# Position and bias moved from a selector matmul to a vector add, transpose items reordered, tail-head attention output merged per pair

A Trainium2 kernel in raw Bass, reviewed for correctness before it was run.

## The reference

~~~python
import numpy as np
import jax
import jax.numpy as jnp
def _softmax(x, axis=-1):
    return jax.nn.softmax(x, axis=axis)
def _gelu(x):
    return jax.nn.gelu(x, approximate=True)
def _silu(x):
    return jax.nn.silu(x)
def _sigmoid(x):
    return jax.nn.sigmoid(x)
def _layernorm(x, axis=-1, eps=1e-05):
    m = jnp.mean(x, axis=axis, keepdims=True)
    v = jnp.var(x, axis=axis, keepdims=True)
    return (x - m) / jnp.sqrt(v + eps)
def _scatter_add(tgt, idx, src, axis=0):
    return tgt.at[idx].add(src)
def _segment_sum(src, seg, n):
    return jax.ops.segment_sum(src, seg, n)
kernel_name = 'mk_vit_tower_postln_d1_tok_img768_r4_ac5911'
def setup_inputs(seed: int=0):
    np.random.seed(seed)
    _w = jnp.asarray
    def _rec_inputs():
        import jax
        import jax.numpy as jnp
        _rk = jax.random.key(seed)
        x = -0.00040386 + 0.999972 * jax.random.normal(jax.random.fold_in(_rk, 1), (32, 64, 64, 3), jnp.float32)
        return x
    x = _rec_inputs()
    def _L0_tok_setup():
        import jax, jax.numpy as jnp
        import numpy as np
        IMG = 64
        PATCH = 16
        C = 3
        D = 192
        NP_ = (IMG // PATCH) ** 2
        B = 64
        def _patchify(x):
            Bn, H, Wd, Cn = x.shape
            hp, wp = (H // PATCH, Wd // PATCH)
            x = x.reshape(Bn, hp, PATCH, wp, PATCH, Cn)
            x = x.transpose(0, 1, 3, 2, 4, 5)
            return x.reshape(Bn, hp * wp, PATCH * PATCH * Cn)
        key = jax.random.key(seed)
        k1, k2, k3 = jax.random.split(key, 3)
        x = jax.random.normal(k1, (B, IMG, IMG, C), dtype=jnp.float32)
        patch_dim = C * PATCH * PATCH
        W = jax.random.normal(k2, (patch_dim, D), dtype=jnp.float32) / np.sqrt(patch_dim)
        b = jnp.zeros((D,), dtype=jnp.float32)
        pos_emb = jax.random.normal(k3, (NP_, D), dtype=jnp.float32) * 0.02
        return {'x': x, 'W': W, 'b': b, 'pos_emb': pos_emb}
    _L0_tok_all = _L0_tok_setup()
    _L0_tok_in = {k: v for k, v in _L0_tok_all.items() if k in ('W', 'b', 'pos_emb')}
    del _L0_tok_all
    def _L0_attn_setup():
        import jax, jax.numpy as jnp
        import numpy as np
        SEQ, BATCH, EMBED = (512, 4, 192)
        NUM_HEADS = 12
        HEAD_DIM = EMBED // NUM_HEADS
        SCALING = HEAD_DIM ** (-0.5)
        key = jax.random.key(seed)
        ks = jax.random.split(key, 9)
        std = 0.02
        d = {'x': jax.random.normal(ks[0], (SEQ, BATCH, EMBED), dtype=jnp.float32)}
        for i, n in enumerate(['q', 'k', 'v', 'out']):
            d[f'W{n}'] = jax.random.normal(ks[1 + 2 * i], (EMBED, EMBED), dtype=jnp.float32) * std
            d[f'b{n}'] = jax.random.normal(ks[2 + 2 * i], (EMBED,), dtype=jnp.float32) * std
        return d
    _L0_attn_all = _L0_attn_setup()
    _L0_attn_in = {k: v for k, v in _L0_attn_all.items() if k in ('Wq', 'bq', 'Wk', 'bk', 'Wv', 'bv', 'Wout', 'bout')}
    del _L0_attn_all
    def _L0_ffn_setup():
        import jax, jax.numpy as jnp
        import numpy as np
        E = 8
        K = 2
        D = 192
        I = 768
        B, S = (2, 512)
        key = jax.random.key(seed)
        ks = jax.random.split(key, 8)
        x = jax.random.normal(ks[0], (B, S, D), dtype=jnp.float32)
        W1 = jax.random.normal(ks[1], (E, D, I), dtype=jnp.float32) * 0.02
        b1 = jnp.zeros((E, I), dtype=jnp.float32)
        W2 = jax.random.normal(ks[2], (E, I, D), dtype=jnp.float32) * 0.02
        b2 = jnp.zeros((E, D), dtype=jnp.float32)
        Wr = jax.random.normal(ks[3], (D, E), dtype=jnp.float32) * 0.02
        br = jnp.zeros((E,), dtype=jnp.float32)
        return {'x': x, 'W1': W1, 'b1': b1, 'W2': W2, 'b2': b2, 'Wr': Wr, 'br': br}
    _L0_ffn_all = _L0_ffn_setup()
    _L0_ffn_in = {k: v for k, v in _L0_ffn_all.items() if k in ('W1', 'b1', 'W2', 'b2', 'Wr', 'br')}
    del _L0_ffn_all
    return {'x': x, 'L0_tok_W': _L0_tok_in['W'], 'L0_tok_b': _L0_tok_in['b'], 'L0_tok_pos_emb': _L0_tok_in['pos_emb'], 'L0_attn_Wq': _L0_attn_in['Wq'], 'L0_attn_bq': _L0_attn_in['bq'], 'L0_attn_Wk': _L0_attn_in['Wk'], 'L0_attn_bk': _L0_attn_in['bk'], 'L0_attn_Wv': _L0_attn_in['Wv'], 'L0_attn_bv': _L0_attn_in['bv'], 'L0_attn_Wout': _L0_attn_in['Wout'], 'L0_attn_bout': _L0_attn_in['bout'], 'L0_ffn_W1': _L0_ffn_in['W1'], 'L0_ffn_b1': _L0_ffn_in['b1'], 'L0_ffn_W2': _L0_ffn_in['W2'], 'L0_ffn_b2': _L0_ffn_in['b2'], 'L0_ffn_Wr': _L0_ffn_in['Wr'], 'L0_ffn_br': _L0_ffn_in['br']}
def reference(x, L0_tok_W, L0_tok_b, L0_tok_pos_emb, L0_attn_Wq, L0_attn_bq, L0_attn_Wk, L0_attn_bk, L0_attn_Wv, L0_attn_bv, L0_attn_Wout, L0_attn_bout, L0_ffn_W1, L0_ffn_b1, L0_ffn_W2, L0_ffn_b2, L0_ffn_Wr, L0_ffn_br):
    import jax
    import jax.numpy as jnp
    def _L0_tok_ref(x, W, b, pos_emb):
        import jax, jax.numpy as jnp
        import numpy as np
        IMG = 64
        PATCH = 16
        C = 3
        D = 192
        NP_ = (IMG // PATCH) ** 2
        B = 64
        def _patchify(x):
            Bn, H, Wd, Cn = x.shape
            hp, wp = (H // PATCH, Wd // PATCH)
            x = x.reshape(Bn, hp, PATCH, wp, PATCH, Cn)
            x = x.transpose(0, 1, 3, 2, 4, 5)
            return x.reshape(Bn, hp * wp, PATCH * PATCH * Cn)
        patches = _patchify(x)
        proj = jnp.einsum('bnd,de->bne', patches, W) + b
        return proj + pos_emb[None, :, :]
    def _L0_attn_ref(x, Wq, bq, Wk, bk, Wv, bv, Wout, bout):
        import jax, jax.numpy as jnp
        import numpy as np
        SEQ, BATCH, EMBED = (512, 4, 192)
        NUM_HEADS = 12
        HEAD_DIM = EMBED // NUM_HEADS
        SCALING = HEAD_DIM ** (-0.5)
        T, B, E = x.shape
        H, Dh = (NUM_HEADS, HEAD_DIM)
        q = (x @ Wq.T + bq) * SCALING
        k = x @ Wk.T + bk
        v = x @ Wv.T + bv
        q = q.reshape(T, B * H, Dh).transpose(1, 0, 2)
        k = k.reshape(T, B * H, Dh).transpose(1, 0, 2)
        v = v.reshape(T, B * H, Dh).transpose(1, 0, 2)
        scores = jnp.einsum('bqd,bkd->bqk', q, k)
        probs = jax.nn.softmax(scores.astype(jnp.float32), axis=-1).astype(scores.dtype)
        attn = jnp.einsum('bqk,bkd->bqd', probs, v)
        attn = attn.transpose(1, 0, 2).reshape(T, B, E)
        return attn @ Wout.T + bout
    def _L0_ffn_ref(x, W1, b1, W2, b2, Wr, br):
        import jax, jax.numpy as jnp
        import numpy as np
        E = 8
        K = 2
        D = 192
        I = 768
        B, S = (2, 512)
        Bv, Sv, Dv = x.shape
        xf = x.reshape(-1, Dv)
        logits = xf @ Wr + br
        gates = jax.nn.softmax(logits, axis=-1)
        top_g, top_i = jax.lax.top_k(gates, K)
        out = jnp.zeros_like(xf)
        for e in range(E):
            w_e = jnp.sum(top_g * (top_i == e), axis=-1)
            h = jax.nn.gelu(xf @ W1[e] + b1[e], approximate=False)
            y = h @ W2[e] + b2[e]
            out = out + w_e[:, None] * y
        return out.reshape(Bv, Sv, Dv)
    h = _L0_tok_ref(x, L0_tok_W, L0_tok_b, L0_tok_pos_emb)
    h = _layernorm(h + _L0_attn_ref(h, L0_attn_Wq, L0_attn_bq, L0_attn_Wk, L0_attn_bk, L0_attn_Wv, L0_attn_bv, L0_attn_Wout, L0_attn_bout), axis=-1)
    h = _layernorm(h + _L0_ffn_ref(h, L0_ffn_W1, L0_ffn_b1, L0_ffn_W2, L0_ffn_b2, L0_ffn_Wr, L0_ffn_br), axis=-1)
    return h
_drawn_inputs = setup_inputs
def setup_inputs(seed=0):
    import zlib
    import numpy as np
    out = dict(_drawn_inputs(seed))
    spreads = {'L0_tok_b': (0.0, 0.1),
     'L0_ffn_b1': (0.0, 0.8),
     'L0_ffn_b2': (0.0, 0.309),
     'L0_ffn_br': (0.0, 0.331)}
    factors = {'L0_tok_pos_emb': 2.764,
     'L0_attn_Wq': 8.0,
     'L0_attn_bq': 8.0,
     'L0_attn_Wk': 8.0,
     'L0_attn_bk': 8.0,
     'L0_attn_Wv': 3.346,
     'L0_attn_bv': 8.0,
     'L0_attn_Wout': 3.262,
     'L0_ffn_W1': 2.774}
    for name, (base, spread) in spreads.items():
        noise = np.random.default_rng([zlib.crc32(name.encode()), seed]).standard_normal(out[name].shape)
        drawn = base * np.exp(spread * noise) if base else spread * noise
        out[name] = jnp.asarray(drawn.astype(out[name].dtype))
    for name, factor in factors.items():
        out[name] = (out[name] * factor).astype(out[name].dtype)
    return out
~~~

## The kernel before

This version passed the check below.

Parts that the change does not touch are left out, as marked.

~~~python
from contextlib import ExitStack
import concourse.bass as bass
from concourse import mybir
F32 = mybir.dt.float32
F32R = mybir.dt.float32r
U32 = mybir.dt.uint32
ALU = mybir.AluOpType
ACT = mybir.ActivationFunctionType
AX = mybir.AxisListType.X
P = 128
PATCH = 16
CHANNELS = 3
HEADS = 12
TOP_K = 2
LN_EPS = 1e-5
BANK = 512
WARM_START = 10
def build(nc, x, tok_w, tok_b, pos, wq, bq, wk, bk, wv, bv, wout, bout, w1, b1, w2, b2, wr, br, out):
    IMGS, SIDE = x.shape[0], x.shape[1]
    E = tok_w.shape[1]
    NP = SIDE // PATCH
    PATCHES = NP * NP
    TOKENS = IMGS * PATCHES
    PATCH_DIM = PATCH * PATCH * CHANNELS
    RUN = PATCH * CHANNELS
    KC = PATCH_DIM // P
    HD = E // HEADS
    EH = E // 2
    PAIR = 2 * HD
    RT = P // PAIR
    EA, EB = P, E - P
    EXPERTS, HID = w1.shape[0], w1.shape[2]
    HT = HID // P
    HALF = TOKENS // 2
    SCALE = float(HD) ** -0.5
    AS = NP * 2 * IMGS
    BS = AS // 2
    SC = AS + BS
    SLOTS = SC // IMGS
    assert NP * IMGS == P and KC * P == PATCH_DIM and 2 * EB == P and PAIR == IMGS and RT == NP
    assert HEADS * HD == E and EB == 2 * PAIR
    assert EXPERTS == 8 and TOKENS == BANK and NP == 4 and HT == 6
    W1A, W1B = slice(0, HID), slice(HID, 2 * HID)
    with ExitStack() as ctx:
        def sb(name, shape, dt=F32):
            return ctx.enter_context(nc.sbuf_tensor(name, shape, dt))
        def sem(name):
            return ctx.enter_context(nc.semaphore(name))
        low = ctx.enter_context(nc.psum_tensor("banks_0_3", [P, 4, BANK], F32))
        high = ctx.enter_context(nc.psum_tensor("banks_4_7", [P, 4, BANK], F32))
        bank = [(low if i < 4 else high)[:, i % 4, :] for i in range(8)]
        ident = sb("ident", [P, P])
        pos_sb = sb("pos_sb", [PATCHES + 1, E])
        pos_sel = sb("pos_sel", [PATCHES + 1, NP, NP, IMGS])
        w_nat = [sb(f"{n}_nat", [EH, 2, E]) for n in ("wq", "wk", "wv", "wout")]
        wT = [sb(f"{n}T", [EH, 2, E]) for n in ("wq", "wk", "wv")]
        woutT_a = sb("woutT_a", [EA, E])
        woutT_b = sb("woutT_b", [P, E])
        BROWS = EXPERTS * HT + 4
        QA, QB, KA, KB = range(EXPERTS * HT, BROWS)
# ... lines 61 to 65 left out
        b2_sb = sb("b2_sb", [EXPERTS, E])
        wr_a = sb("wr_a", [EA, EXPERTS])
        wr_b = sb("wr_b", [EB, EXPERTS])
        in_block = sb("in_block", [P, RT, 2])
        in_block2 = sb("in_block2", [P, 2, 2])
        is_head = sb("is_head", [P, 2])
        is_head_b = sb("is_head_b", [P, 1])
        eps = sb("eps", [P, 1])
        expert_no = sb("expert_no", [P, EXPERTS])
        h_tok = sb("h_tok", [P, NP, E])
        h_bout = sb("h_bout", [P, NP, E])
        hT = sb("hT", [EH, 2, TOKENS])
        row_max = sb("row_max", [P, RT, SLOTS])
        row_sum = sb("row_sum", [P, RT, SLOTS])
        row_inv = sb("row_inv", [P, RT, SLOTS])
        attnT_a = sb("attnT_a", [EA, TOKENS])
        attnT_b = sb("attnT_b", [P, TOKENS])
        y1 = sb("y1", [P, NP, E])
        stats = sb("stats", [P, NP, 6])
# ... lines 85 to 87 left out
        x1 = sb("x1", [P, NP, E])
        x1_tail = sb("x1_tail", [P, NP, 2, EB])
        xa = sb("xa", [P, TOKENS])
        xb = sb("xb", [P, TOKENS])
# ... lines 92 to 117 left out
        def stage(scope):
            return lambda name, shape: scope.enter_context(nc.sbuf_tensor(name, shape, F32))
# ... lines 120 to 125 left out
        with ExitStack() as attention:
# ... lines 127 to 136 left out
            v_raw = of("v_raw", [P, NP, E])
            v_tok = of("v_tok", [P, NP, E])
        RAW = 3
        h_raw = [sb(f"h_raw{i}", [P, TOKENS]) for i in range(RAW)]
# ... lines 141 to 145 left out
        tokw_in = [sem(f"tokw_in{i}") for i in range(2)]
        pos_in = sem("pos_in")
        small_in = sem("small_in")
        raw1_in = [sem(f"raw1_in{i}") for i in range(2)]
        raw2_in = [sem(f"raw2_in{i}") for i in range(2)]
        out_done = sem("out_done")
        pool_step = sem("pool_step")
        ident_ready = sem("ident_ready")
        pos_sel_ready = sem("pos_sel_ready")
        masks_ready = sem("masks_ready")
        tp_full = sem("tp_full")
        tp_act = sem("tp_act")
        tp_dve = sem("tp_dve")
        pack_ready = sem("pack_ready")
        h_done = sem("h_done")
        h_act = sem("h_act")
        h_dve = sem("h_dve")
        hb_ready = sem("hb_ready")
        qk_done = sem("qk_done")
        v_done = sem("v_done")
        q_ready = sem("q_ready")
        k_ready = sem("k_ready")
# ... lines 168 to 205 left out
        out_ready = sem("out_ready")
        x_src = x.rearrange("b (hp i) w c -> hp b (i w c)", hp=NP)
        x_half = xin.shape[1] // 2
        x_runs = xin[:, :].rearrange("p (s i wp r) -> p s wp i r", s=2, i=PATCH // 2, wp=NP)
        x_pack_runs = x_pack[:, :, :].rearrange("p wp (s i r) -> p s wp i r", s=2, i=PATCH // 2)
        tokw_src = tok_w.rearrange("(c p) e -> p c e", p=P)
        out_dst = out.rearrange("b (hp wp) e -> wp hp b e", hp=NP)
        w2_src = w2.rearrange("e (t p) d -> e p t d", p=P)
        pos_sel_v = pos_sel[:, :, :, :].rearrange("k w h b -> k w (h b)")
        T_X = [0, 1, 2, 5, 6, 7]
        T_WQ, T_WK, T_BIAS, T_WV, T_WOUT, T_H = 3, 4, 8, 9, 10, 11
        def wait_item_slot(pe, n):
            if n >= 4:
                pe.wait_ge(tp_dve if n % 2 else tp_act, (n - 4) // 2 + 1)
        def tile_bank(t, par):
            return (t + 2 * par) % 4
        ORDER = [("up", 0), ("up", 1), ("down", 0), ("up", 2), ("down", 1), ("up", 3), ("up", 4),
                 ("down", 2), ("up", 5), ("down", 3)]
        def by_patch(a):
            return a[:, :].rearrange("p (wp hp q) -> p hp wp q", wp=NP, hp=NP)
        block = ctx.enter_context(nc.Block())
        @block.sync
        def _(sp):
            for half in range(2):
                cols = slice(x_half * half, x_half * (half + 1))
                sp.dma_start(xin[:, cols], x_src[:, :, cols]) \
                    .then_inc(x_in[half], 16)
                chunks = slice(KC // 2 * half, KC // 2 * (half + 1))
                sp.dma_start(tokw_sb[:, chunks, :], tokw_src[:, chunks, :]).then_inc(tokw_in[half], 16)
            sp.dma_start(bias_rows[0:EXPERTS * HT, :],
                         b1.rearrange("e (t p) -> (e t) p", p=P)).then_inc(bias_in, 16)
            for row, src in ((QA, bq), (KA, bk)):
                src = src.unsqueeze(0)
                sp.dma_start(bias_rows[row:row + 1, :], src[:, 0:EA]).then_inc(bias_in, 16)
                sp.dma_start(bias_rows[row + 1:row + 2, :].rearrange("p (a e) -> p a e", a=2),
                             src[:, EA:E].unsqueeze(1).broadcast_to([1, 2, EB])) \
                    .then_inc(bias_in, 16)
            for n, w in ((2, wv), (3, wout)):
                sp.dma_start(w_nat[n][:, :, :], w.rearrange("(c p) e -> p c e", p=EH)) \
                    .then_inc(w_in[n], 16)
            def load_w1(e, slot):
                sp.dma_start(raw1[slot][:, W1A], w1[e, 0:EA, :]).then_inc(raw1_in[slot], 16)
                for half in range(2):
                    sp.dma_start(raw1[slot][EB * half:EB * (half + 1), W1B], w1[e, EA:E, :]) \
# ... lines 250 to 266 left out
            sp.wait_ge(out_done, 16 * NP)
        @block.gpsimd
        def _(pool):
            steps = [0]
            def chain(ins):
                steps[0] += 1
                ins.then_inc(pool_step, 1)
                pool.wait_ge(pool_step, steps[0])
            chain(nc.gpsimd.memset(ident[:, :], 0.0))
            nc.gpsimd.affine_select(out=ident[:, :], in_=ident[:, :], compare_op=ALU.not_equal,
                                    fill=1.0, base=0, pattern=[[-1, P]],
                                    channel_multiplier=1).then_inc(ident_ready, 1)
            pool.dma_start(pos_sb[0:PATCHES, :], pos).then_inc(pos_in, 16)
            pool.dma_start(pos_sb[PATCHES:PATCHES + 1, :], tok_b.unsqueeze(0)).then_inc(pos_in, 16)
            chain(nc.gpsimd.memset(pos_sel[:, :, :, :], 0.0))
            chain(nc.gpsimd.affine_select(out=pos_sel[:, :, :, :], in_=pos_sel[:, :, :, :],
                                          compare_op=ALU.not_equal, fill=1.0, base=0,
                                          pattern=[[-1, NP], [-NP, NP], [0, IMGS]],
                                          channel_multiplier=1))
            nc.gpsimd.affine_select(out=pos_sel[:, :, :, :], in_=pos_sel[:, :, :, :],
                                    compare_op=ALU.not_equal, fill=1.0, base=-PATCHES,
                                    pattern=[[0, NP], [0, NP], [0, IMGS]],
                                    channel_multiplier=1).then_inc(pos_sel_ready, 1)
            chain(nc.gpsimd.memset(in_block[:, :, :], 1.0))
            chain(nc.gpsimd.affine_select(out=in_block[:, :, :], in_=in_block[:, :, :],
                                          compare_op=ALU.is_ge, fill=0.0, base=0,
                                          pattern=[[-PAIR, RT], [-HD, 2]], channel_multiplier=1))
            chain(nc.gpsimd.affine_select(out=in_block[:, :, :], in_=in_block[:, :, :],
                                          compare_op=ALU.is_ge, fill=0.0, base=HD - 1,
                                          pattern=[[PAIR, RT], [HD, 2]], channel_multiplier=-1))
            chain(nc.gpsimd.tensor_tensor(in_block2[:, :, :], in_block[:, 0:2, :],
                                          in_block[:, 2:4, :], ALU.add))
            chain(nc.gpsimd.tensor_tensor(is_head[:, :], in_block2[:, 0, :], in_block2[:, 1, :],
                                          ALU.add))
            chain(nc.gpsimd.iota(expert_no[:, :], pattern=[[1, EXPERTS]], base=0,
                                 channel_multiplier=0, allow_small_or_imprecise_dtypes=True))
            nc.gpsimd.memset(eps[:, :], LN_EPS).then_inc(masks_ready, 1)
            pool.dma_start(bv_bc[:, :], bv.partition_broadcast(P)).then_inc(small_in, 16)
            pool.dma_start(bout_bc[:, :], bout.partition_broadcast(P)).then_inc(small_in, 16)
            pool.dma_start(br_bc[:, :], br.partition_broadcast(P)).then_inc(small_in, 16)
            pool.dma_start(b2_sb[:, :], b2).then_inc(small_in, 16)
            pool.dma_start(wr_a[:, :], wr[0:EA, :]).then_inc(small_in, 16)
            pool.dma_start(wr_b[:, :], wr[EA:E, :]).then_inc(small_in, 16)
            def split_w1(slot, e):
                pool.wait_ge(w1_hi_ready, e + 1)
                nc.gpsimd.tensor_tensor(w1_lo[slot][:, :], raw1[slot][:, W1A],
                                        w1_hi[slot][:, W1A].bitcast(F32), ALU.subtract) \
                    .then_inc(w1_lo_ready, 1)
                pool.wait_ge(w1_lo_ready, e * 2 + 1)
                tail = w1_hi[slot][EB:P, W1B]
                nc.gpsimd.tensor_tensor(tail, raw1[slot][EB:P, W1B], tail.bitcast(F32),
                                        ALU.subtract).then_inc(w1_lo_ready, 1)
                pool.wait_ge(w1_lo_ready, e * 2 + 2)
            def split_w2(slot, e):
                pool.wait_ge(w2_hi_ready, e + 1)
                nc.gpsimd.tensor_tensor(w2_s[slot][:, :, 1, :], raw2[slot][:, :, :],
                                        w2_s[slot][:, :, 0, :].bitcast(F32), ALU.subtract) \
                    .then_inc(w2_lo_ready, 1)
            pool.wait_ge(small_in, 16 * 6)
            pool.wait_ge(h_act, 2)
            pool.wait_ge(h_dve, 2)
            nc.gpsimd.tensor_tensor(h_bout[:, :, :], h_tok[:, :, :],
                                    bout_bc[:, :].unsqueeze(1).broadcast_to([P, NP, E]),
                                    ALU.add).then_inc(hb_ready, 1)
            split_w1(0, 0)
            pool.wait_ge(v_raw_ready, NP)
            nc.gpsimd.tensor_tensor(v_tok[:, :, :], v_raw[:, :, :],
                                    bv_bc[:, :].unsqueeze(1).broadcast_to([P, NP, E]),
                                    ALU.add).then_inc(v_ready, 1)
            for r in range(RT):
                pool.wait_ge(sinv, r + 1)
                nc.gpsimd.tensor_tensor(
                    prob[:, r, :].rearrange("p (a k) -> p a k", k=IMGS),
                    expd[:, r, :].rearrange("p (a k) -> p a k", k=IMGS),
                    row_inv[:, r, :].unsqueeze(2).broadcast_to([P, SLOTS, IMGS]),
                    ALU.mult).then_inc(prob_ready, 1)
            split_w1(1, 1)
# ... lines 344 to 350 left out
        def _(act):
            for n, w in enumerate((wq, wk)):
                act.dma_start(w_nat[n][:, :, :], w.rearrange("(c p) e -> p c e", p=EH)) \
                    .then_inc(w_in[n], 16)
            def take_item(n, dst, src):
                act.wait_ge(tp_full, n + 1)
                nc.scalar.copy(dst, src).then_inc(tp_act, 1)
            def pack(half):
                act.wait_ge(x_in[half], 16)
                nc.scalar.copy(x_pack_runs[:, half, 3], x_runs[:, half, 3]).then_inc(pack_ready, 1)
            pack(0)
            take_item(0, xT[:, 0, :], bank[0])
            take_item(2, xT[:, 2, :], bank[2])
            pack(1)
            take_item(T_WK, wT[1][:, :, :].rearrange("p c e -> p (c e)"), bank[0][0:EH, 0:2 * E])
            take_item(6, xT[:, 4, :], bank[2])
            take_item(T_BIAS, bias_cols[:, :], bank[0][:, 0:BROWS])
            for wp in range(2):
                act.wait_ge(h_done, wp + 1)
                nc.scalar.copy(h_tok[:, wp, :], bank[4 + wp][:, 0:E]).then_inc(h_act, 1)
            act.wait_ge(tp_full, T_WOUT + 1)
            nc.scalar.copy(woutT_b[:, :], bank[2][:, E:2 * E])
            take_item(T_WOUT, woutT_a[:, :], bank[2][:, 0:E])
            take_item(T_H + 1, hT[:, 1, :], bank[(T_H + 1) % 4][0:EH, :])
            act.wait_ge(qk_done, 1)
            nc.scalar.activation(q_a[:, :], bank[0], ACT.Identity,
                                 bias=bias_cols[:, QA:QA + 1]).then_inc(q_ready, 1)
            act.wait_ge(qk_done, 3)
            nc.scalar.activation(q_b[:, :], bank[2][:, 0:HALF], ACT.Identity,
                                 bias=bias_cols[:, QB:QB + 1]).then_inc(q_ready, 1)
            for wp in range(NP):
                act.wait_ge(v_done, wp + 1)
                nc.scalar.copy(v_raw[:, wp, :], bank[4 + wp][:, 0:E]).then_inc(v_raw_ready, 1)
            for r in range(RT):
                act.wait_ge(ssub, r + 1)
                nc.scalar.activation(expd[:, r, :], shifted[:, r, :], ACT.Exp,
                                     scale=SCALE).then_inc(sexp, 1)
            act.wait_ge(attn_done, 1)
            nc.scalar.activation(by_patch(attnT_b), low[:, :, 0:NP * IMGS]
                                 .rearrange("p hp (wp q) -> p hp wp q", q=IMGS), ACT.Copy,
                                 scale=is_head_b[:, 0:1]).then_inc(attnT_b_ready, 1)
            act.wait_ge(ln, 2 * NP)
            nc.scalar.activation(std[:, :], mv[:, :, 1], ACT.Sqrt, bias=eps[:, 0:1]).then_inc(ln_std, 1)
            act.wait_ge(x1T_done, 1)
            nc.scalar.copy(xa[:, :], bank[4]).then_inc(xa_act, 1)
            nc.scalar.copy(xa_hi[:, :], bank[4]).then_inc(xa_act, 1)
            act.wait_ge(rt, 3)
            nc.scalar.activation(lexp[:, :, :], lshift[:, :, :], ACT.Exp).then_inc(rt_exp, 1)
            def gelu(tile, n, b1_col, par, h_free):
                act.wait_ge(s1_done, n + 1)
                bias = bias_cols[:, bass.ds(b1_col, 1)]
                src = bank[tile_bank(tile, par)][:, :]
# ... lines 403 to 408 left out
            for t in range(HT):
                def free(t=t):
                    if t >= RAW:
                        act.wait_ge(h_lo_ready, t - RAW + 1)
                gelu(t, t, t, 0, free)
            def up_step(e, par_next):
                for t in range(HT):
                    n = e * HT + (HT + t)
                    def free(t=t, n=n):
                        act.wait_ge(h_lo_ready, n - (RAW - 1))
                        if t == 0:
                            act.wait_ge(s2_done, e * NP + NP)
                    gelu(t, n, n, par_next, free)
            with act.Fori(0, (EXPERTS - 2) // 2) as i:
# ... lines 423 to 425 left out
            for wp in range(NP):
                act.wait_ge(ln, 2 * NP + 2 * (wp + 1))
                nc.scalar.activation(std[:, wp:wp + 1], mv[:, wp, 1:2], ACT.Sqrt,
                                     bias=eps[:, 0:1]).then_inc(ln_std, 1)
        @block.vector
        def _(dve):
            def take_item(n, dst, src):
                dve.wait_ge(tp_full, n + 1)
                nc.vector.tensor_copy(dst, src).then_inc(tp_dve, 1)
            nc.vector.memset(acc[:, :, :, :], 0.0).then_inc(rt, 1)
            dve.wait_ge(ident_ready, 1)
# ... lines 437 to 448 left out
            pack(0)
            take_item(1, xT[:, 1, :], bank[1])
            take_item(T_WQ, wT[0][:, :, :].rearrange("p c e -> p (c e)"), bank[3][0:EH, 0:2 * E])
            pack(1)
            take_item(5, xT[:, 3, :], bank[1])
            take_item(7, xT[:, 5, :], bank[3])
            take_item(T_WV, wT[2][:, :, :].rearrange("p c e -> p (c e)"), bank[1][0:EH, 0:2 * E])
            for wp in range(2, NP):
                dve.wait_ge(h_done, wp + 1)
                nc.vector.tensor_copy(h_tok[:, wp, :], bank[4 + wp][:, 0:E]).then_inc(h_dve, 1)
            take_item(T_H, hT[:, 0, :], bank[T_H % 4][0:EH, :])
            hi_w1(0, 48)
            dve.wait_ge(masks_ready, 1)
            nc.vector.tensor_copy(is_head_b[0:EB, :], is_head[0:EB, 0:1]).then_inc(attn_step, 1)
            nc.vector.tensor_copy(is_head_b[EB:P, :], is_head[EB:P, 1:2]).then_inc(attn_step, 1)
            dve.wait_ge(tp_act, T_BIAS // 2 + 1)
            def expand_k(dst, src, col):
                for h in range(2):
                    ins = nc.vector.tensor_scalar(dst[:, :, h, :],
                                                  src.rearrange("p (a k) -> p a k", k=IMGS),
                                                  bias_cols[:, col:col + 1],
                                                  is_head[:, h:h + 1], ALU.add, ALU.mult)
                ins.then_inc(k_ready, 1)
            dve.wait_ge(qk_done, 2)
# ... lines 473 to 484 left out
            def invert(r):
                dve.wait_ge(sexp, r + 1)
                nc.vector.tensor_reduce(row_sum[:, r, :],
                                        expd[:, r, :].rearrange("p (a k) -> p a k", k=IMGS),
                                        AX, ALU.add).then_inc(ssum, 1)
                dve.wait_ge(ssum, r + 1)
                nc.vector.reciprocal(row_inv[:, r, :], row_sum[:, r, :]).then_inc(sinv, 1)
            def turn(r):
                dve.wait_ge(prob_ready, r + 1)
                nc.vector.transpose(probT[:, r, :], prob[:, r, :]).then_inc(probT_ready, 1)
            shift(0)
            shift(1)
# ... lines 497 to 503 left out
            invert(3)
            turn(2)
            hi_w1(1, 48)
            turn(3)
            both = high[:, :, 0:AS].rearrange("p hp (wp h q) -> p hp wp h q", h=2, q=IMGS)
            dve.wait_ge(attn_done, 2)
            nc.vector.tensor_scalar(by_patch(attn_first), both[:, :, :, 0, :], is_head[:, 0:1],
                                    None, ALU.mult).then_inc(attn_step, 1)
            dve.wait_ge(attn_step, 3)
            for wp in range(NP):
                nc.vector.scalar_tensor_tensor(
                    out=by_patch(attnT_a)[:, :, wp, :], in0=both[:, :, wp, 1, :],
                    scalar=is_head[:, 1:2], in1=by_patch(attn_first)[:, :, wp, :],
                    op0=ALU.mult, op1=ALU.add).then_inc(attnT_ready, 1)
            hi_w2(0, 16)
            ln_count = [0]
            def ln_step(ins):
                ln_count[0] += 1
                ins.then_inc(ln, 1)
            dve.wait_ge(hb_ready, 1)
            for wp in range(NP):
                dve.wait_ge(proj_done, wp + 1)
                nc.vector.tensor_tensor(y1[:, wp, :], bank[wp][:, 0:E], h_bout[:, wp, :],
                                        ALU.add).then_inc(x1_ready, 1)
            for wp in range(NP):
                dve.wait_ge(x1_ready, wp + 1)
# ... lines 530 to 554 left out
            rt_count = [1]
            def rt_step(ins, wait=True):
                rt_count[0] += 1
                ins.then_inc(rt, 1)
# ... lines 559 to 568 left out
            rt_step(nc.vector.tensor_tensor(lshift[:, :, :], logit[:, :, :], by_tile(lmax[:, :]),
                                            ALU.subtract), wait=False)
            def h_split(t, par, gelus):
                dve.wait_ge(gelu_done, gelus)
# ... lines 573 to 575 left out
            dve.wait_ge(rt_exp, 1)
            nc.vector.tensor_reduce(lsum[:, :], lexp[:, :, :], AX, ALU.add).then_inc(rt, 1)
            for wp in range(NP):
                nc.vector.max(top[:, wp, :], lexp[:, wp, :]).then_inc(rt, 1)
# ... lines 580 to 588 left out
            for wp in range(NP):
                rt_step(nc.vector.tensor_scalar(first[:, wp, :], expert_no[:, :],
                                                top_no[:, wp, 0:1], None, ALU.is_equal), wait=False)
            h_split(1, 0, 4)
            dve.wait_ge(rt, rt_count[0])
            for wp in range(NP):
                rt_step(nc.vector.scalar_tensor_tensor(
                    out=chosen[:, wp, :], in0=expert_no[:, :], scalar=top_no[:, wp, 1:2],
                    in1=first[:, wp, :], op0=ALU.is_equal, op1=ALU.add), wait=False)
            dve.wait_ge(rt, rt_count[0])
            rt_step(nc.vector.tensor_tensor(gate_u[:, :, :], lexp[:, :, :], chosen[:, :, :],
# ... lines 600 to 607 left out
            for wp in range(NP):
                dve.wait_ge(s2_done, wp + 1)
                nc.vector.tensor_tensor(acc[:, wp, 0, :], bank[4 + wp][:, 0:E], x1[:, wp, :],
                                        ALU.add).then_inc(acc_ready, 1)
            dve.wait_ge(gate_ready, 1)
            def combine(e, wp):
                dve.wait_ge(s2_done, e * NP + (NP + wp + 1))
                dve.wait_ge(acc_ready, e * NP + (wp + 1))
                nc.vector.scalar_tensor_tensor(
                    out=acc[:, wp, :, :].rearrange("p a e -> p (a e)"), in0=bank[4 + wp][:, 0:2 * E],
                    scalar=gate[:, wp, bass.ds(e, 1)],
                    in1=acc[:, wp, :, :].rearrange("p a e -> p (a e)"),
                    op0=ALU.mult, op1=ALU.add).then_inc(acc_ready, 1)
            def step(e, par, landed1, landed2):
                if landed1 is not None:
# ... lines 623 to 633 left out
            for wp in range(NP):
# ... lines 635 to 637 left out
                nc.vector.tensor_tensor(y2[:, wp, :], acc[:, wp, 0, :], acc[:, wp, 1, :],
                                        ALU.add).then_inc(y2_ready, 1)
                dve.wait_ge(y2_ready, 3 * wp + 1)
                ln_step(nc.vector.bn_stats(stats[:, wp, :], y2[:, wp, :]))
# ... lines 642 to 650 left out
        def _(pe):
            def item(n, outs_ins):
                wait_item_slot(pe, n)
                for o, i_ in outs_ins:
# ... lines 655 to 667 left out
            def embed(c):
                n = T_X[c]
                pe.wait_ge(tp_dve if n % 2 else tp_act, n // 2 + 1)
                for wp in range(NP):
                    mm = pe.matmul(bank[4 + wp][:, 0:E], xT[:, c, P * wp:P * (wp + 1)],
                                   tokw_sb[:, c, :], start=(c == 0), stop=(c == KC - 1))
                    if c == KC - 1:
                        mm.then_inc(h_done, 1)
            pe.wait_ge(pack_ready, NP)
            turn_x(0)
            turn_x(1)
            turn_x(2)
            pe.wait_ge(tokw_in[0], 16)
            embed(0)
            embed(1)
            turn_w(T_WQ, 0)
            pe.wait_ge(pos_sel_ready, 1)
            pe.wait_ge(pos_in, 32)
            for wp in range(NP):
                pe.matmul(bank[4 + wp][:, 0:E], pos_sel_v[:, wp, :], pos_sb[:, :],
                          start=False, stop=False)
            embed(2)
            turn_w(T_WK, 1)
            pe.wait_ge(pack_ready, 2 * NP)
            turn_x(3)
            turn_x(4)
            turn_x(5)
            pe.wait_ge(tokw_in[1], 16)
            embed(3)
            pe.wait_ge(bias_in, 16 * 5)
            item(T_BIAS, [(bank[T_BIAS % 4][:, 0:BROWS], bias_rows[:, :])])
            embed(4)
            embed(5)
            turn_w(T_WV, 2)
            pe.wait_ge(w_in[3], 16)
            wait_item_slot(pe, T_WOUT)
            for half in range(2):
                for co in range(2):
                    pe.matmul(bank[T_WOUT % 4][EB * half:EB * (half + 1),
                                               E + EH * co:E + EH * (co + 1)],
                              w_nat[3][:, co, EA:E], ident[0:EH, 0:EH], start=True, stop=True)
            item(T_WOUT, [(bank[T_WOUT % 4][:, EH * co:EH * (co + 1)], w_nat[3][:, co, 0:EA])
                          for co in range(2)])
            pe.wait_ge(h_act, 2)
            pe.wait_ge(h_dve, 2)
            for ci in range(2):
                n = T_H + ci
                item(n, [(bank[n % 4][0:EH, P * wp:P * (wp + 1)],
                          h_tok[:, wp, EH * ci:EH * (ci + 1)]) for wp in range(NP)])
            pe.wait_ge(tp_dve, T_H // 2 + 1)
            pe.wait_ge(tp_act, (T_H + 1) // 2 + 1)
            for n, w in ((0, 0), (1, 1)):
                for ci in range(2):
                    mm = pe.matmul(bank[n][:, :], wT[w][:, ci, 0:EA], hT[:, ci, :],
                                   start=(ci == 0), stop=(ci == 1))
                mm.then_inc(qk_done, 1)
            for n, w in ((2, 0), (3, 1)):
                for half in range(2):
                    for ci in range(2):
                        mm = pe.matmul(bank[n][EB * half:EB * (half + 1), 0:HALF],
                                       wT[w][:, ci, EA:E], hT[:, ci, HALF * half:HALF * (half + 1)],
                                       start=(ci == 0), stop=(ci == 1))
                mm.then_inc(qk_done, 1)
            for wp in range(NP):
                for ci in range(2):
                    mm = pe.matmul(bank[4 + wp][:, 0:E], hT[:, ci, P * wp:P * (wp + 1)],
                                   wT[2][:, ci, :], start=(ci == 0), stop=(ci == 1))
                mm.then_inc(v_done, 1)
            pe.wait_ge(q_ready, 2)
            pe.wait_ge(k_ready, 2)
            for r in range(RT):
                rows = slice(PAIR * r, PAIR * (r + 1))
                for wp in range(NP):
                    for hp in range(NP):
                        a = wp * NP + hp
                        pe.matmul(bank[r][IMGS * hp:IMGS * (hp + 1), 2 * IMGS * wp:2 * IMGS * (wp + 1)],
# ... lines 744 to 746 left out
                for w in range(NP // 2):
                    for hp in range(NP):
                        a = w * NP + hp
                        at = AS + 2 * IMGS * w
                        mm = pe.matmul(bank[r][IMGS * hp:IMGS * (hp + 1), at:at + 2 * IMGS],
                                       q_b[rows, IMGS * a:IMGS * (a + 1)],
                                       k_exp_b[rows, a, :, :].rearrange("p h k -> p (h k)"),
                                       start=True, stop=True)
                mm.then_inc(score_done, 1)
            pe.wait_ge(v_ready, 1)
            pe.wait_ge(ssub, RT)
            def attend(r):
                pe.wait_ge(probT_ready, r + 1)
                out_rows = slice(PAIR * r, PAIR * (r + 1))
                half, pair = divmod(r, 2)
                for w in range(NP // 2):
                    wp = NP // 2 * half + w
                    for h in range(2):
                        row, at = EB * h + PAIR * pair, AS + IMGS * (2 * w + h)
                        for hp in range(NP):
                            rows = slice(IMGS * hp, IMGS * (hp + 1))
                            last_b = pe.matmul(bank[hp][row:row + PAIR, IMGS * wp:IMGS * (wp + 1)],
                                               v_tok[rows, wp, EA + PAIR * pair:EA + PAIR * (pair + 1)],
                                               probT[rows, r, at:at + IMGS], start=True, stop=True)
                for wp in range(NP):
                    cols = slice(2 * IMGS * wp, 2 * IMGS * (wp + 1))
                    for hp in range(NP):
                        rows = slice(IMGS * hp, IMGS * (hp + 1))
                        last_a = pe.matmul(bank[4 + hp][out_rows, cols],
                                           v_tok[rows, wp, PAIR * r:PAIR * (r + 1)],
                                           probT[rows, r, cols], start=True, stop=True)
                return last_b, last_a
            for r in range(RT):
                last_b, last_a = attend(r)
            last_b.then_inc(attn_done, 1)
            last_a.then_inc(attn_done, 1)
            for wp in range(NP):
                tok = slice(P * wp, P * (wp + 1))
                pe.wait_ge(attnT_ready, wp + 1)
                pe.wait_ge(attnT_b_ready, 1)
                pe.matmul(bank[wp][:, 0:E], attnT_b[:, tok], woutT_b[:, :], start=True, stop=False)
                pe.matmul(bank[wp][:, 0:E], attnT_a[:, tok], woutT_a[:, :], start=False, stop=True) \
                    .then_inc(proj_done, 1)
            for b in range(2):
                for wp in range(NP):
                    pe.wait_ge(x1_ready, NP + 2 + NP * b + wp)
                    src = x1_tail[:, wp, :, :].rearrange("p a e -> p (a e)") if b else \
                        x1[:, wp, 0:EA]
                    mm = pe.transpose(bank[4 + b][:, P * wp:P * (wp + 1)], src, ident[:, :])
                mm.then_inc(x1T_done, 1)
            def router_logits():
                for wp in range(NP):
                    tok = slice(P * wp, P * (wp + 1))
                    dst = bank[4][:, EXPERTS * wp:EXPERTS * (wp + 1)]
                    pe.matmul(dst, xa[:, tok], wr_a[:, :], start=True, stop=False)
                    mm = pe.matmul(dst, xb[0:EB, tok], wr_b[:, :], start=False, stop=True)
                mm.then_inc(logit_done, 1)
            def up(t, par, first=False):
                b = bank[tile_bank(t, par)][:, :]
                cols = slice(P * t, P * (t + 1))
# ... lines 807 to 815 left out
            def down(wp, par):
                tok = slice(P * wp, P * (wp + 1))
                def hi(t, start=False, stop=False):
                    return pe.matmul(bank[4 + wp][:, 0:2 * E], h_hi[par][:, t, tok],
                                     w2_s[par][:, t, :, :].rearrange("p a e -> p (a e)"),
# ... lines 821 to 844 left out
            for wp in range(NP):
                pe.matmul(bank[4 + wp][:, 0:E], gateT[:, P * wp:P * (wp + 1)], b2_sb[:, :],
                          start=True, stop=True).then_inc(s2_done, 1)
            def step(e, par):
                for kind, k in ORDER:
# ... lines 850 to 869 left out
_INS = ["x", "L0_tok_W", "L0_tok_b", "L0_tok_pos_emb", "L0_attn_Wq", "L0_attn_bq", "L0_attn_Wk",
        "L0_attn_bk", "L0_attn_Wv", "L0_attn_bv", "L0_attn_Wout", "L0_attn_bout", "L0_ffn_W1",
        "L0_ffn_b1", "L0_ffn_W2", "L0_ffn_b2", "L0_ffn_Wr", "L0_ffn_br"]
def kernel(**inputs):
# ... lines 874 to 878 left out
    for name in _INS:
        a = np.ascontiguousarray(inputs[name])
        arrays[f"in_{name}_dram"] = a
        args.append(nc.dram_tensor(f"in_{name}_dram", a.shape, mybir.dt.from_np(a.dtype),
# ... lines 883 to 885 left out
    out = nc.dram_tensor("out_0_dram", shape, F32, kind="ExternalOutput").ap()
# ... lines 887 to 890 left out
~~~

## The change

The position embedding and token bias no longer go through the tensor engine. GpSimd loads them broadcast over partitions and sums them into `pos_bias`, and the vector engine adds that sum while it evacuates each patch-column bank into `h_tok`. The transposes of `h_tok` now come before those of Wv and Wout, and the scalar engine no longer copies `h_tok`. In attention, the last four heads are computed with one 64-column matmul per head pair in place of two 32-column ones, and the scalar engine applies the head mask while it spreads the two heads over the two halves of `attnT_b`.

~~~diff
--- before.py
+++ after.py
@@ -49,10 +49,11 @@
         low = ctx.enter_context(nc.psum_tensor("banks_0_3", [P, 4, BANK], F32))
         high = ctx.enter_context(nc.psum_tensor("banks_4_7", [P, 4, BANK], F32))
         bank = [(low if i < 4 else high)[:, i % 4, :] for i in range(8)]
         ident = sb("ident", [P, P])
-        pos_sb = sb("pos_sb", [PATCHES + 1, E])
-        pos_sel = sb("pos_sel", [PATCHES + 1, NP, NP, IMGS])
+        pos_bc = sb("pos_bc", [P, NP, E])
+        tokb_bc = sb("tokb_bc", [P, E])
+        pos_bias = sb("pos_bias", [P, NP, E])
         w_nat = [sb(f"{n}_nat", [EH, 2, E]) for n in ("wq", "wk", "wv", "wout")]
         wT = [sb(f"{n}T", [EH, 2, E]) for n in ("wq", "wk", "wv")]
         woutT_a = sb("woutT_a", [EA, E])
         woutT_b = sb("woutT_b", [P, E])
@@ -68,9 +69,8 @@
         wr_b = sb("wr_b", [EB, EXPERTS])
         in_block = sb("in_block", [P, RT, 2])
         in_block2 = sb("in_block2", [P, 2, 2])
         is_head = sb("is_head", [P, 2])
-        is_head_b = sb("is_head_b", [P, 1])
         eps = sb("eps", [P, 1])
         expert_no = sb("expert_no", [P, EXPERTS])
         h_tok = sb("h_tok", [P, NP, E])
         h_bout = sb("h_bout", [P, NP, E])
@@ -150,16 +150,15 @@
         raw2_in = [sem(f"raw2_in{i}") for i in range(2)]
         out_done = sem("out_done")
         pool_step = sem("pool_step")
         ident_ready = sem("ident_ready")
-        pos_sel_ready = sem("pos_sel_ready")
+        pos_ready = sem("pos_ready")
         masks_ready = sem("masks_ready")
         tp_full = sem("tp_full")
         tp_act = sem("tp_act")
         tp_dve = sem("tp_dve")
         pack_ready = sem("pack_ready")
         h_done = sem("h_done")
-        h_act = sem("h_act")
         h_dve = sem("h_dve")
         hb_ready = sem("hb_ready")
         qk_done = sem("qk_done")
         v_done = sem("v_done")
@@ -210,20 +209,19 @@
         x_pack_runs = x_pack[:, :, :].rearrange("p wp (s i r) -> p s wp i r", s=2, i=PATCH // 2)
         tokw_src = tok_w.rearrange("(c p) e -> p c e", p=P)
         out_dst = out.rearrange("b (hp wp) e -> wp hp b e", hp=NP)
         w2_src = w2.rearrange("e (t p) d -> e p t d", p=P)
-        pos_sel_v = pos_sel[:, :, :, :].rearrange("k w h b -> k w (h b)")
         T_X = [0, 1, 2, 5, 6, 7]
-        T_WQ, T_WK, T_BIAS, T_WV, T_WOUT, T_H = 3, 4, 8, 9, 10, 11
+        T_WQ, T_WK, T_BIAS, T_H, T_WV, T_WOUT = 3, 4, 8, 9, 11, 12
         def wait_item_slot(pe, n):
             if n >= 4:
                 pe.wait_ge(tp_dve if n % 2 else tp_act, (n - 4) // 2 + 1)
         def tile_bank(t, par):
             return (t + 2 * par) % 4
         ORDER = [("up", 0), ("up", 1), ("down", 0), ("up", 2), ("down", 1), ("up", 3), ("up", 4),
                  ("down", 2), ("up", 5), ("down", 3)]
         def by_patch(a):
-            return a[:, :].rearrange("p (wp hp q) -> p hp wp q", wp=NP, hp=NP)
+            return a.rearrange("p (wp hp q) -> p hp wp q", wp=NP, hp=NP)
         block = ctx.enter_context(nc.Block())
         @block.sync
         def _(sp):
             for half in range(2):
@@ -275,19 +273,13 @@
             chain(nc.gpsimd.memset(ident[:, :], 0.0))
             nc.gpsimd.affine_select(out=ident[:, :], in_=ident[:, :], compare_op=ALU.not_equal,
                                     fill=1.0, base=0, pattern=[[-1, P]],
                                     channel_multiplier=1).then_inc(ident_ready, 1)
-            pool.dma_start(pos_sb[0:PATCHES, :], pos).then_inc(pos_in, 16)
-            pool.dma_start(pos_sb[PATCHES:PATCHES + 1, :], tok_b.unsqueeze(0)).then_inc(pos_in, 16)
-            chain(nc.gpsimd.memset(pos_sel[:, :, :, :], 0.0))
-            chain(nc.gpsimd.affine_select(out=pos_sel[:, :, :, :], in_=pos_sel[:, :, :, :],
-                                          compare_op=ALU.not_equal, fill=1.0, base=0,
-                                          pattern=[[-1, NP], [-NP, NP], [0, IMGS]],
-                                          channel_multiplier=1))
-            nc.gpsimd.affine_select(out=pos_sel[:, :, :, :], in_=pos_sel[:, :, :, :],
-                                    compare_op=ALU.not_equal, fill=1.0, base=-PATCHES,
-                                    pattern=[[0, NP], [0, NP], [0, IMGS]],
-                                    channel_multiplier=1).then_inc(pos_sel_ready, 1)
+            for hp in range(NP):
+                pool.dma_start(pos_bc[IMGS * hp:IMGS * (hp + 1), :, :].rearrange("p w e -> p (w e)"),
+                               pos[NP * hp:NP * (hp + 1), :].rearrange("w e -> (w e)")
+                               .partition_broadcast(IMGS)).then_inc(pos_in, 16)
+            pool.dma_start(tokb_bc[:, :], tok_b.partition_broadcast(P)).then_inc(pos_in, 16)
             chain(nc.gpsimd.memset(in_block[:, :, :], 1.0))
             chain(nc.gpsimd.affine_select(out=in_block[:, :, :], in_=in_block[:, :, :],
                                           compare_op=ALU.is_ge, fill=0.0, base=0,
                                           pattern=[[-PAIR, RT], [-HD, 2]], channel_multiplier=1))
@@ -321,11 +313,14 @@
                 pool.wait_ge(w2_hi_ready, e + 1)
                 nc.gpsimd.tensor_tensor(w2_s[slot][:, :, 1, :], raw2[slot][:, :, :],
                                         w2_s[slot][:, :, 0, :].bitcast(F32), ALU.subtract) \
                     .then_inc(w2_lo_ready, 1)
+            pool.wait_ge(pos_in, 16 * (NP + 1))
+            nc.gpsimd.tensor_tensor(pos_bias[:, :, :], pos_bc[:, :, :],
+                                    tokb_bc[:, :].unsqueeze(1).broadcast_to([P, NP, E]),
+                                    ALU.add).then_inc(pos_ready, 1)
             pool.wait_ge(small_in, 16 * 6)
-            pool.wait_ge(h_act, 2)
-            pool.wait_ge(h_dve, 2)
+            pool.wait_ge(h_dve, NP)
             nc.gpsimd.tensor_tensor(h_bout[:, :, :], h_tok[:, :, :],
                                     bout_bc[:, :].unsqueeze(1).broadcast_to([P, NP, E]),
                                     ALU.add).then_inc(hb_ready, 1)
             split_w1(0, 0)
@@ -364,15 +359,12 @@
             pack(1)
             take_item(T_WK, wT[1][:, :, :].rearrange("p c e -> p (c e)"), bank[0][0:EH, 0:2 * E])
             take_item(6, xT[:, 4, :], bank[2])
             take_item(T_BIAS, bias_cols[:, :], bank[0][:, 0:BROWS])
-            for wp in range(2):
-                act.wait_ge(h_done, wp + 1)
-                nc.scalar.copy(h_tok[:, wp, :], bank[4 + wp][:, 0:E]).then_inc(h_act, 1)
+            take_item(T_H + 1, hT[:, 1, :], bank[(T_H + 1) % 4][0:EH, :])
             act.wait_ge(tp_full, T_WOUT + 1)
-            nc.scalar.copy(woutT_b[:, :], bank[2][:, E:2 * E])
-            take_item(T_WOUT, woutT_a[:, :], bank[2][:, 0:E])
-            take_item(T_H + 1, hT[:, 1, :], bank[(T_H + 1) % 4][0:EH, :])
+            nc.scalar.copy(woutT_b[:, :], bank[T_WOUT % 4][:, E:2 * E])
+            take_item(T_WOUT, woutT_a[:, :], bank[T_WOUT % 4][:, 0:E])
             act.wait_ge(qk_done, 1)
             nc.scalar.activation(q_a[:, :], bank[0], ACT.Identity,
                                  bias=bias_cols[:, QA:QA + 1]).then_inc(q_ready, 1)
             act.wait_ge(qk_done, 3)
@@ -385,11 +377,13 @@
                 act.wait_ge(ssub, r + 1)
                 nc.scalar.activation(expd[:, r, :], shifted[:, r, :], ACT.Exp,
                                      scale=SCALE).then_inc(sexp, 1)
             act.wait_ge(attn_done, 1)
-            nc.scalar.activation(by_patch(attnT_b), low[:, :, 0:NP * IMGS]
-                                 .rearrange("p hp (wp q) -> p hp wp q", q=IMGS), ACT.Copy,
-                                 scale=is_head_b[:, 0:1]).then_inc(attnT_b_ready, 1)
+            tail = low[0:EB, :, 0:AS].rearrange("p hp (wp h q) -> p hp wp h q", h=2, q=IMGS)
+            for h in range(2):
+                nc.scalar.activation(by_patch(attnT_b[EB * h:EB * (h + 1), :]), tail[:, :, :, h, :],
+                                     ACT.Copy, scale=is_head[0:EB, h:h + 1]) \
+                    .then_inc(attnT_b_ready, 1)
             act.wait_ge(ln, 2 * NP)
             nc.scalar.activation(std[:, :], mv[:, :, 1], ACT.Sqrt, bias=eps[:, 0:1]).then_inc(ln_std, 1)
             act.wait_ge(x1T_done, 1)
             nc.scalar.copy(xa[:, :], bank[4]).then_inc(xa_act, 1)
@@ -451,17 +445,18 @@
             take_item(T_WQ, wT[0][:, :, :].rearrange("p c e -> p (c e)"), bank[3][0:EH, 0:2 * E])
             pack(1)
             take_item(5, xT[:, 3, :], bank[1])
             take_item(7, xT[:, 5, :], bank[3])
-            take_item(T_WV, wT[2][:, :, :].rearrange("p c e -> p (c e)"), bank[1][0:EH, 0:2 * E])
-            for wp in range(2, NP):
+            dve.wait_ge(pos_ready, 1)
+            for wp in range(NP):
                 dve.wait_ge(h_done, wp + 1)
-                nc.vector.tensor_copy(h_tok[:, wp, :], bank[4 + wp][:, 0:E]).then_inc(h_dve, 1)
+                nc.vector.tensor_tensor(h_tok[:, wp, :], bank[4 + wp][:, 0:E], pos_bias[:, wp, :],
+                                        ALU.add).then_inc(h_dve, 1)
             take_item(T_H, hT[:, 0, :], bank[T_H % 4][0:EH, :])
+            take_item(T_WV, wT[2][:, :, :].rearrange("p c e -> p (c e)"),
+                      bank[T_WV % 4][0:EH, 0:2 * E])
             hi_w1(0, 48)
             dve.wait_ge(masks_ready, 1)
-            nc.vector.tensor_copy(is_head_b[0:EB, :], is_head[0:EB, 0:1]).then_inc(attn_step, 1)
-            nc.vector.tensor_copy(is_head_b[EB:P, :], is_head[EB:P, 1:2]).then_inc(attn_step, 1)
             dve.wait_ge(tp_act, T_BIAS // 2 + 1)
             def expand_k(dst, src, col):
                 for h in range(2):
                     ins = nc.vector.tensor_scalar(dst[:, :, h, :],
@@ -506,15 +501,15 @@
             hi_w1(1, 48)
             turn(3)
             both = high[:, :, 0:AS].rearrange("p hp (wp h q) -> p hp wp h q", h=2, q=IMGS)
             dve.wait_ge(attn_done, 2)
-            nc.vector.tensor_scalar(by_patch(attn_first), both[:, :, :, 0, :], is_head[:, 0:1],
+            nc.vector.tensor_scalar(by_patch(attn_first[:, :]), both[:, :, :, 0, :], is_head[:, 0:1],
                                     None, ALU.mult).then_inc(attn_step, 1)
-            dve.wait_ge(attn_step, 3)
+            dve.wait_ge(attn_step, 1)
             for wp in range(NP):
                 nc.vector.scalar_tensor_tensor(
-                    out=by_patch(attnT_a)[:, :, wp, :], in0=both[:, :, wp, 1, :],
-                    scalar=is_head[:, 1:2], in1=by_patch(attn_first)[:, :, wp, :],
+                    out=by_patch(attnT_a[:, :])[:, :, wp, :], in0=both[:, :, wp, 1, :],
+                    scalar=is_head[:, 1:2], in1=by_patch(attn_first[:, :])[:, :, wp, :],
                     op0=ALU.mult, op1=ALU.add).then_inc(attnT_ready, 1)
             hi_w2(0, 16)
             ln_count = [0]
             def ln_step(ins):
@@ -680,13 +675,8 @@
             pe.wait_ge(tokw_in[0], 16)
             embed(0)
             embed(1)
             turn_w(T_WQ, 0)
-            pe.wait_ge(pos_sel_ready, 1)
-            pe.wait_ge(pos_in, 32)
-            for wp in range(NP):
-                pe.matmul(bank[4 + wp][:, 0:E], pos_sel_v[:, wp, :], pos_sb[:, :],
-                          start=False, stop=False)
             embed(2)
             turn_w(T_WK, 1)
             pe.wait_ge(pack_ready, 2 * NP)
             turn_x(3)
@@ -697,8 +687,13 @@
             pe.wait_ge(bias_in, 16 * 5)
             item(T_BIAS, [(bank[T_BIAS % 4][:, 0:BROWS], bias_rows[:, :])])
             embed(4)
             embed(5)
+            pe.wait_ge(h_dve, NP)
+            for ci in range(2):
+                n = T_H + ci
+                item(n, [(bank[n % 4][0:EH, P * wp:P * (wp + 1)],
+                          h_tok[:, wp, EH * ci:EH * (ci + 1)]) for wp in range(NP)])
             turn_w(T_WV, 2)
             pe.wait_ge(w_in[3], 16)
             wait_item_slot(pe, T_WOUT)
             for half in range(2):
@@ -707,21 +702,17 @@
                                                E + EH * co:E + EH * (co + 1)],
                               w_nat[3][:, co, EA:E], ident[0:EH, 0:EH], start=True, stop=True)
             item(T_WOUT, [(bank[T_WOUT % 4][:, EH * co:EH * (co + 1)], w_nat[3][:, co, 0:EA])
                           for co in range(2)])
-            pe.wait_ge(h_act, 2)
-            pe.wait_ge(h_dve, 2)
-            for ci in range(2):
-                n = T_H + ci
-                item(n, [(bank[n % 4][0:EH, P * wp:P * (wp + 1)],
-                          h_tok[:, wp, EH * ci:EH * (ci + 1)]) for wp in range(NP)])
             pe.wait_ge(tp_dve, T_H // 2 + 1)
             pe.wait_ge(tp_act, (T_H + 1) // 2 + 1)
+            pe.wait_ge(tp_act, T_WOUT // 2 + 1)
             for n, w in ((0, 0), (1, 1)):
                 for ci in range(2):
                     mm = pe.matmul(bank[n][:, :], wT[w][:, ci, 0:EA], hT[:, ci, :],
                                    start=(ci == 0), stop=(ci == 1))
                 mm.then_inc(qk_done, 1)
+            pe.wait_ge(tp_dve, T_WV // 2 + 1)
             for n, w in ((2, 0), (3, 1)):
                 for half in range(2):
                     for ci in range(2):
                         mm = pe.matmul(bank[n][EB * half:EB * (half + 1), 0:HALF],
@@ -760,15 +751,15 @@
                 out_rows = slice(PAIR * r, PAIR * (r + 1))
                 half, pair = divmod(r, 2)
                 for w in range(NP // 2):
                     wp = NP // 2 * half + w
-                    for h in range(2):
-                        row, at = EB * h + PAIR * pair, AS + IMGS * (2 * w + h)
-                        for hp in range(NP):
-                            rows = slice(IMGS * hp, IMGS * (hp + 1))
-                            last_b = pe.matmul(bank[hp][row:row + PAIR, IMGS * wp:IMGS * (wp + 1)],
-                                               v_tok[rows, wp, EA + PAIR * pair:EA + PAIR * (pair + 1)],
-                                               probT[rows, r, at:at + IMGS], start=True, stop=True)
+                    at = AS + 2 * IMGS * w
+                    for hp in range(NP):
+                        rows = slice(IMGS * hp, IMGS * (hp + 1))
+                        last_b = pe.matmul(bank[hp][PAIR * pair:PAIR * (pair + 1),
+                                                    2 * IMGS * wp:2 * IMGS * (wp + 1)],
+                                           v_tok[rows, wp, EA + PAIR * pair:EA + PAIR * (pair + 1)],
+                                           probT[rows, r, at:at + 2 * IMGS], start=True, stop=True)
                 for wp in range(NP):
                     cols = slice(2 * IMGS * wp, 2 * IMGS * (wp + 1))
                     for hp in range(NP):
                         rows = slice(IMGS * hp, IMGS * (hp + 1))
@@ -782,9 +773,9 @@
             last_a.then_inc(attn_done, 1)
             for wp in range(NP):
                 tok = slice(P * wp, P * (wp + 1))
                 pe.wait_ge(attnT_ready, wp + 1)
-                pe.wait_ge(attnT_b_ready, 1)
+                pe.wait_ge(attnT_b_ready, 2)
                 pe.matmul(bank[wp][:, 0:E], attnT_b[:, tok], woutT_b[:, :], start=True, stop=False)
                 pe.matmul(bank[wp][:, 0:E], attnT_a[:, tok], woutT_a[:, :], start=False, stop=True) \
                     .then_inc(proj_done, 1)
             for b in range(2):
~~~

## The check

The check is the build for the chip, then a run in the instruction-level simulator with its race detector on. The run must end, and the outputs must be finite and agree with the reference within bounds. The ways it can end:

A. it passes
B. a data race: two accesses to the same memory (SBUF, PSUM or DRAM) that nothing orders, a PSUM bank conflict among them
C. a semaphore race: a wait that different increments can meet, or an increment or clear that is not ordered with a wait and can change what the wait sees
D. deadlock or hang: instructions wait on each other for ever, whether the build finds the cycle, the simulator stops, or the run times out
E. NaN or inf turns up in an output or on the way
F. wrong values: finite, but they differ from the reference by more than the check allows
G. a read of memory that was never written or still holds another tile's data, or an access out of bounds
H. the build refuses the kernel: no space, an operand or instruction that the hardware rules do not allow, or a check of the builder such as low-precision accumulation
I. the chip stops the program with an error

## The review, before the run

**Transpose items (highest risk: numbers and banks moved).** The PE order is 0–8, then `T_H`=9, 10, `T_WV`=11, `T_WOUT`=12, so `tp_full` still counts in item order.
- DVE takes 1, 3, 5, 7, 9, 11 and `tp_dve` ends at 6. ACT takes 0, 2, 4, 6, 8, 10, 12 and `tp_act` ends at 7. Both program orders match.
- Slot waits: item 9 (bank 1) needs `tp_dve`≥3, so item 5 is out. Item 10 (bank 2) needs `tp_act`≥4, item 6. Item 11 (bank 3) needs `tp_dve`≥4, item 7. Item 12 (bank 0) needs `tp_act`≥5, the bias item.
- The wout tail matmuls sit behind the explicit `wait_item_slot(pe, T_WOUT)`. Both consumers read `bank[T_WOUT % 4]`.

**QK reuse of banks 0–3.**
- Bank 0 is covered by `tp_act, T_WOUT // 2 + 1` = 7. ACT copies `woutT_b` just before the incrementing `woutT_a` copy, so in-order completion covers both.
- Bank 1 is covered by `tp_dve`≥5 and bank 2 by `tp_act`≥6.
- Bank 3 and `wT[2]` are covered by the new `pe.wait_ge(tp_dve, T_WV // 2 + 1)` = 6.
- `bias_cols`, written and later read by ACT, is ordered through item 12's wait and `qk_done`.

**`h_tok`.** DVE is now the only writer, with four increments of `h_dve`. PE and GpSimd both wait for `NP`. That PE wait also frees banks 4–7 before the V matmuls. The embed chain keeps `start=(c == 0)` and its stop at c=5, so removing the middle matmul leaves one whole accumulation group per bank.

**Deadlock.** `pos_ready` depends only on DMAs and on GpSimd's own chain. DVE takes items 5 and 7 before waiting on it, so `embed(5)` can finish. ACT's wait for item 10 needs DVE and PE progress, and through `pos_ready` GpSimd's. No cycle.

**`pos_bias`.** Partition is hp·32+b, as in `x_src`. Rows `pos[NP*hp:NP*(hp+1)]` flatten to 768 values per partition, giving pos[4·hp+w], the same index the old selector used. The four DMAs cover all 128 partitions. With `tok_b` there are five increments of 16, and `16 * (NP + 1)` is the full total, so no partial count is trusted.

**Tail attention.** `at = AS + 64w` spans slots (w,0) and (w,1), so the output columns are wp·64+h·32+q.
- r=0,1 fill wp 0–1 and r=2,3 fill wp 2–3, in rows 0–31 and 32–63. The read `low[0:EB, :, 0:AS]` is therefore fully written.
- Each row tile hp keeps its own bank, and no group accumulates.
- The scores are already consumed, by `pe.wait_ge(ssub, RT)`.
- `woutT_b` repeats its 64 rows, so head 0 in rows 0–63 and head 1 in rows 64–127 still sum correctly.

**ACT evacuation.** The h=1 instruction reads PSUM partitions 0–63 and writes SBUF partitions 64–127. This is the place that deserves least trust. The output starts on a quadrant boundary, and the input and scale both start at partition 0. `is_head` has period 32 in the partition, so `is_head[0:EB, 1:2]` is the right mask.
- The patterns have three free dimensions, like the existing DVE read of `both`.
- `is_head` is written by GpSimd and reaches ACT through `masks_ready`, DVE, `probT_ready`, PE and `attn_done`.
- Two increments of `attnT_b_ready` meet the wait for 2 before the projection overwrites banks 0–3.

**Other counts.** `attn_step` now has one increment and a wait for 1. `by_patch` takes an access pattern and its visible callers were updated.

**Space.** `pos_bc`, `tokb_bc` and `pos_bias` take 6912 B per partition against 2816 B before, about 4 KiB more. A rough total stays below trn2's usable SBUF, but some allocations are not shown. The staged attention buffers are first written after `qk_done`, behind all embed reads.

**Numerics.** Only the order of an fp32 addition changes.

Chances: A 0.85, B 0.04, C 0.01, D 0.02, E 0.01, F 0.02, G 0.01, H 0.04, I 0.00.

Forecast: A

## The result

The version passed the check.

## Why

The run ended clean, and no run with a part left out is shown. What follows rests on the code.

**Renumbered transpose items.** An item's number sets its bank, the engine that drains it and its wait. The PE now issues 9 and 10 (`T_H`), then 11 (`T_WV`), then 12 (`T_WOUT`). DVE and ACT drain the odd and even items in the same rising order.
- By `(n - 4) // 2 + 1`, items 9 to 12 wait for `tp_dve` 3, `tp_act` 4, `tp_dve` 4 and `tp_act` 5. Those are the copies of items 5, 6, 7 and 8, the last users of banks 1, 2, 3 and 0.
- Had DVE kept Wv before `h_tok`, it would have waited for item 11. The PE would have been held ahead of it at `pe.wait_ge(h_dve, NP)`, a deadlock (not run).

**Banks 0 to 3 before Q and K.** `T_WOUT` moved from bank 2 to bank 0 and `T_WV` from bank 1 to bank 3. The old two waits reach only items 9 and 10.
- `pe.wait_ge(tp_act, T_WOUT // 2 + 1)` asks for 7 and frees bank 0.
- `pe.wait_ge(tp_dve, T_WV // 2 + 1)` asks for 6, frees bank 3 and makes `wT[2]` ready for V.
- Without either line a matmul could write a bank that a copy still reads (not run).

**Position and bias.** Partition `32*hp + b` receives `pos[NP*hp:NP*(hp+1)]`, so column block w holds row 4·hp + w. The removed selector chose the same row.
- Five DMAs share `pos_in`, and `pool.wait_ge(pos_in, 16 * (NP + 1))` asks for all 80. A smaller count would have let the add read partitions that had not landed.
- `h_tok` has one writer. Its four increments of `h_dve` meet the waits for `NP` on PE and GpSimd. The PE wait also frees banks 4 to 7 for V.

**Tail heads.** The old offsets were `AS + IMGS * (2 * w + h)`. Heads h = 0 and 1 are adjacent, so one matmul from `AS + 2 * IMGS * w` covers both.
- Four rounds fill rows 0 to 63 and columns 0 to 255 of each low bank, exactly what `low[0:EB, :, 0:AS]` reads.
- ACT spreads head h, masked by column h of `is_head`, to rows `EB * h` onward of `attnT_b`. `woutT_b` holds the same tail weights in both halves, so the projection sums both heads.
- The loop gives two increments, and `pe.wait_ge(attnT_b_ready, 2)` asks for two. Left at 1, the projection could have overwritten a bank and read `attnT_b` before the second instruction finished (not run).

**Removed steps.** Two increments of `attn_step` went away with `is_head_b`, and the wait fell from 3 to 1. A wait left at 3 would have hung DVE (not run).

**Space.** The new tensors take 6912 bytes per partition against 2816 for `pos_sb` and `pos_sel`, and the build accepted them.

The pass does not show how large the error is or whether the change is faster. Some waits in the left-out lines are known to agree only because the run passed.

## On a chip

No chip run is shown. The Trainium skill's PSUM page says colliding accesses to one bank and quadrant raise an error and are not arbitrated. The code keeps ACT's read in banks 0 to 3 while the PE writes banks 4 to 7, but the ScalarE instruction that reads partitions 0 to 63 and writes 64 to 127 has only the build and the simulator behind it.

## The review in hindsight

The forecast was right. The deciding step was counting the renumbered items: "Item 9 (bank 1) needs `tp_dve`≥3, so item 5 is out", carried on to the Q and K matmuls, where "Bank 3 and `wT[2]` are covered by the new `pe.wait_ge(tp_dve, T_WV // 2 + 1)` = 6." That closed the largest risk with numbers on both sides of each wait.

The check of the position layout against the old selector, and of the tail columns as wp·64+h·32+q, closed two wrong-value paths.

Two statements were weaker than the rest. "A rough total stays below trn2's usable SBUF" was given without the sum, and only the 4 KiB growth was shown. The ScalarE write into other partitions was rightly named as least trusted, but it was accepted from its start partitions and pattern shape, with no rule cited that settles it. Neither affected the result.

## What to carry to other kernels

When items in a numbered pipeline are reordered, recompute for each number its bank, its draining engine and its wait, and then recheck the next user of every bank, because the last item in a bank may have changed. When one producer becomes two or a helper step is removed, recount the increments behind every wait on that semaphore. Where several DMAs in flight together share one semaphore, wait for the full sum of their increments: the Trainium skill's DMA page says intermediate values do not tell which bytes have landed.
